# A change to a kernel

A Trainium2 kernel in raw Bass. Each change is traced through the code before it is run; then its result is given, and at the end why.

## The inputs

From the reference program:

~~~python
kernel_name = 'mk_vit_tower_d2_tok_img256_r4_0e9126'
~~~

The reference program's inputs, by name, type and shape:

~~~text
x: float32 [64, 64, 64, 3]
L0_tok_fc0_w: float32 [3, 32]
L0_tok_fc0_b: float32 [32]
L0_tok_ln0_g: float32 [32]
L0_tok_ln0_b: float32 [32]
L0_tok_w1r: float32 [4, 32, 32, 12, 12]
L0_tok_w1i: float32 [4, 32, 32, 12, 12]
L0_tok_w2r: float32 [4, 32, 32, 12, 12]
L0_tok_w2i: float32 [4, 32, 32, 12, 12]
L0_tok_conv_w: float32 [4, 32, 32]
L0_tok_conv_b: float32 [4, 32]
L0_tok_ln_g: float32 [4, 32]
L0_tok_ln_b: float32 [4, 32]
L0_tok_fc1_w: float32 [32, 128]
L0_tok_fc1_b: float32 [128]
L0_tok_fc2_w: float32 [128, 64]
L0_tok_fc2_b: float32 [64]
L0_tok_fc3_w: float32 [64, 1]
L0_tok_fc3_b: float32 [1]
L0_attn_Wqkv: float32 [64, 1536]
L0_attn_bqkv: float32 [1536]
L0_attn_W0: float32 [512, 64]
L0_attn_b0: float32 [64]
L0_ffn_W1: float32 [64, 256]
L0_ffn_b1: float32 [256]
L0_ffn_Wg: float32 [256, 8]
L0_ffn_bg: float32 [8]
L0_ffn_Wd: float32 [8, 256, 64]
L0_ffn_bd: float32 [8, 64]
L1_attn_E: float32 [64, 256]
L1_attn_Dx: float32 [256, 64]
L1_attn_Dy: float32 [256, 64]
L1_ffn_Wg: float32 [64, 8]
L1_ffn_bg: float32 [8]
L1_ffn_bias: float32 [8]
L1_ffn_W1: float32 [8, 64, 128]
L1_ffn_b1: float32 [8, 128]
L1_ffn_W2: float32 [8, 128, 64]
L1_ffn_b2: float32 [8, 64]
~~~

## The kernel

This version passes the check below. Parts that the changes do not touch are left out, as marked.

~~~python
from contextlib import ExitStack
import concourse.bass as bass
from concourse import mybir
import numpy as np
F32 = mybir.dt.float32
I32 = mybir.dt.int32
ALU = mybir.AluOpType
ACT = mybir.ActivationFunctionType
AX = mybir.AxisListType
IMGS, S, CH, CIN = 64, 64, 32, 3
LAYERS, M1, M2 = 4, 12, 12
GROUP, UNITS = 16, 2
GROUPS = IMGS // GROUP
UIMG = GROUP // UNITS
NA, NB = 4, 2
KX = 2 * M1
KQ = M2 // 4
STAGES = LAYERS + 1
NCH = S // 4
UCOLS = S * NA * CH
EPS = 1e-5
AX_EMBED, AX_ROWS, AX_A, AX_B, AX_MIX, AX_C = 1, 4, 4, 2, 3, 4
AX_FWD = AX_A + AX_B + AX_MIX
AX_MLP = 4
AX_STAGE0 = UNITS * (AX_EMBED + AX_ROWS + AX_FWD)
AX_LAYER = UNITS * (AX_C + AX_FWD)
AX_LAST = UNITS * AX_C
AX_GROUP = AX_STAGE0 + (LAYERS - 1) * AX_LAYER + AX_LAST + UNITS * AX_MLP
NEWTON_OPS = 9
LAG = 5
CUBIC = 3 / 8
CHUNKS_GROUP = STAGES * UNITS * NCH
START = 1
MLP_BLOCKS = NB * S // 8
FC1_GROUP = UNITS * MLP_BLOCKS * 2
FC2_GROUP = FC1_GROUP // 2
FC1, FC2 = 128, 64
TOK_DMAS = 4 * NB
def dft_tables():
    n = np.arange(S)
    ky = np.arange(M2)
# ... lines 42 to 45 left out
    fwd_re = np.zeros((2, S, 2, 2, KX))
    fwd_im = np.zeros((2, S, 2, 2, KX))
# ... lines 48 to 87 left out
def tokenizer(nc, t, tok, named):
    ctx = ExitStack()
    def sb(name, shape):
        return ctx.enter_context(nc.sbuf_tensor(name, shape, F32))
    def sem(name):
        return named.enter_context(nc.semaphore(name))
    with ctx:
        mix_scratch = nc.dram_tensor("mix_scratch", (LAYERS, 128, 4 * M1 * KQ * 2 * CH), F32, kind="Internal").ap()
        embw_scratch = nc.dram_tensor("embw_scratch", (97, 8 * NA * CH), F32, kind="Internal").ap()
        start_scratch = nc.dram_tensor("start_scratch", (2, 16), F32, kind="Internal").ap()
        y_scratch = nc.dram_tensor("y_scratch", (UNITS, KX * 2 * CH * 2 * UIMG * M2), F32, kind="Internal").ap()
        h = sb("h", [128, UNITS * NB * S * S])
        pix = sb("pix", [128, UCOLS])
        zq = sb("zq", [128, S * CH * NA // 2])
        mixw = sb("mixw", [128, 4 * M1 * KQ * 2 * CH])
        t_w = sb("t_w", [128, 2 * NB * 2 * M2 * CH])
        MODE = 4 * UIMG
        XC = KX * KQ * 2 * MODE
        xs = sb("xs", [128, XC + MODE])
        HN = NB * M2 * NA
        ys = t_w[:, 768:768 + M1 * HN]
        yn = t_w[:, 768 + M1 * HN:768 + 2 * M1 * HN]
        YC = 2 * 8 * KX * UIMG
        yd = sb("yd", [128, UNITS * YC])
        sq = sb("sq", [128, 2, 512])
        xn = sb("xn", [128, 2, 512])
        ssum = sb("ssum", [128, 4, 16])
        var = sb("var", [128, 4, 16])
        rstd = sb("rstd", [128, 4, 16])
        mhalf = sb("mhalf", [128, 16])
        eps = sb("eps", [128, 16])
        newton_w = sb("newton_w", [128, 4, 16])
        start = sb("start", [1, 24])
        fwd_w = sb("fwd_w", [128, 96])
        fwd_re = sb("fwd_re", [128, 96])
        fwd_im = sb("fwd_im", [128, 96])
        inv_r = sb("inv_r", [96, 128])
        inv_w = sb("inv_w", [128, 128])
        biasw = sb("biasw", [128, 2 * CH])
# ... lines 127 to 134 left out
        def xb_of(u):
            return yd[:, u * YC:u * YC + NA * S * CIN]
        def embw_of(u):
            return yd[0:97, u * YC + 2048:u * YC + 3072]
        def xt_of(u):
            return yd[0:97, u * YC + 1024:u * YC + 2048]
        main2 = [ctx.enter_context(nc.psum_tensor(f"main{i}", [128, 1024], F32)) for i in range(2)]
        tp2 = ctx.enter_context(nc.psum_tensor("tp", [128, 1024], F32))
        main = [main2[i // 2][:, 512 * (i % 2):512 * (i % 2) + 512] for i in range(4)]
        tp = [tp2[:, 512 * i:512 * i + 512] for i in range(2)]
        aux = [ctx.enter_context(nc.psum_tensor(f"aux{i}", [128, 512], F32)) for i in range(2)]
# ... lines 146 to 151 left out
        NRAW = CH * M1 * M2
        NK = NRAW // 2
# ... lines 154 to 165 left out
        with nc.Block() as block:
# ... lines 167 to 206 left out
            def _(dve):
                dve.memset(convw[:, :, :], 0.0).then_inc(p_zero, 1)
                dve.memset(f3w[:, :], 0.0).then_inc(p_zero, 1)
                dve.memset(biasw[:, :], 0.0).then_inc(p_zero, 1)
                dve.memset(dc[:, :, :], 0.0).then_inc(p_zero, 1)
                for j in range(2):
# ... lines 213 to 244 left out
                dve.tensor_tensor(embw_of(0).rearrange("p (m o) -> p m o", o=CH),
                                  mask.unsqueeze(2).to_broadcast([97, 32, CH]),
                                  aux[0][0:97, 0:CH].unsqueeze(1).to_broadcast([97, 32, CH]), ALU.mult).then_inc(p_done, 1)
                dve.wait_ge(p_pe, 2)
                for l in range(LAYERS):
# ... lines 250 to 254 left out
                def load(n):
                    for q, names in enumerate((("w1r", "w1i"), ("w1i", "w1r"), ("w2r", "w2i"), ("w2i", "w2r"))):
                        for v in range(2):
                            act.dma_start(raw[n % 2][v][32 * q:32 * q + 32, :],
                                          t["L0_tok_" + names[v]][n].rearrange("i o x y -> i (o x y)")).then_inc(p_raw[n % 2], 16)
# ... lines 260 to 271 left out
            def _(pe):
                pe.wait_ge(p_small, 16 * N_SMALL)
                pe.wait_ge(p_done, 2)
                pe.matmul(aux[0][0:97, 0:CH], spread, ecen, start=True, stop=True).then_inc(p_pe, 1)
                for l in range(LAYERS):
                    mm = pe.matmul(aux[1][:, 32 * l:32 * l + 32], cload[:, 128 * l:128 * l + 128], cmat,
                                   start=True, stop=True)
                mm.then_inc(p_pe, 1)
# ... lines 280 to 282 left out
        aux_full = [sem(f"aux_full{i}") for i in range(2)]
        aux_free = [sem(f"aux_free{i}") for i in range(2)]
        row_full = [sem(f"row_full{i}") for i in range(2)]
        row_free = [sem(f"row_free{i}") for i in range(2)]
        turn_full, turn_free = (sem(n) for n in ("turn_full", "turn_free"))
        mixw_in, xs_zero, y_ready, y_stored = (sem(n) for n in ("mixw_in", "xs_zero", "y_ready", "y_stored"))
        x_in = [sem(f"x_in{u}") for u in range(UNITS)]
        yd_in = [sem(f"yd_in{u}") for u in range(UNITS)]
        fc1_full, g1_done, fc2_full, g2_done, tok_out = (
            sem(n) for n in ("fc1_full", "g1_done", "fc2_full", "g2_done", "tok_out"))
        hv = h[:, :].rearrange("p (u n w) -> p u n w", u=UNITS, w=S)
        pv = pix[:, :].rearrange("p (c a r) -> p c a r", r=S, a=NA)
        zv = zq[:, :].rearrange("p (r a d e i) -> p r a d e i", r=S // 2, a=NA, d=2, e=2)
        tv = t_w[:, :].rearrange("p (j b s k c) -> p j b s k c", j=2, b=NB, s=2, k=M2)
        mv = mixw[:, :].rearrange("p (f s x y n) -> p f s x y n", f=2, s=2, x=M1, y=KQ)
        xv = xs[:, 0:XC].rearrange("p (x n b k a) -> p x n b k a", x=KX, n=2 * KQ, b=NB, k=4)
        yv = ys.rearrange("p (x b k a) -> p x b k a", x=M1, b=NB, a=NA)
        ydv = yd[0:96, :].rearrange("p (u o s n a) -> p u o s n a", u=UNITS, o=CH // 2, s=2, a=NA)
        def tok_of(u):
            return (pix[:, 4096:8192] if u == 0 else zq[:, :]).rearrange("p (k r b w) -> p k r b w", k=8, r=4, b=NB)
        def base_of(g, s, u, l=None):
            if l is not None:
                return (g * CHUNKS_GROUP + l * (UNITS * NCH) + (START + (UNITS + u) * NCH),
                        g * AX_GROUP + l * AX_LAYER + (START + AX_STAGE0 + u * (AX_LAYER // 2)))
            chunks = g * CHUNKS_GROUP + (START + (s * UNITS + u) * NCH)
            if s == 0:
                return chunks, g * AX_GROUP + (START + u * (AX_STAGE0 // 2))
            done = AX_STAGE0 + (s - 1) * AX_LAYER
            return chunks, g * AX_GROUP + (START + done + u * (AX_C if s == LAYERS else AX_LAYER // 2))
        def turn_of(g, u, l):
            return g * ((LAYERS - 1) * UNITS * NCH) + l * (UNITS * NCH) + (START + u * NCH)
        def after(n, c, depth):
            return n + max(0, c - depth + 1)
        def pe_aux(pe, j, n):
            pe.wait_ge(aux_free[j], n)
        def pe_embed(pe, g, u):
            _, n = base_of(g, 0, u)
            pe.wait_ge(x_in[u], (g + 1) * ((UIMG + 1) * 16))
            for j in range(2):
                pe_aux(pe, j, n)
                for i in range(4):
                    o = (4 * j + i) * 96
                    mm = pe.transpose(aux[j][0:96, 128 * i:128 * i + 128], xb_of(u)[:, o:o + 96], ident[:, :])
                mm.then_inc(aux_full[j], 1)
            for j in range(2):
                pe.wait_ge(aux_free[j], n + 1)
        def pe_inverse(pe, g, s, u, l):
            _, n = base_of(g, s, u, l)
            stage = l if l is not None else s - 1
            pe.wait_ge(yd_in[u], (g * LAYERS + stage + 1) * 16)
            for k in range(2 * AX_C):
                j, a, e = k % 2, k // 2, k % 2
                pe_aux(pe, j, n + k // 2)
                for i in range(8):
                    for half in range(2):
                        mm = pe.matmul(aux[j][64 * half:64 * half + 48, 64 * i:64 * i + 64], ydv[:, u, 8 * e + i, :, :, a].rearrange("p s n -> p (s n)"),
                                       inv_r[:, 64 * half:64 * half + 64], start=True, stop=True, skip_group_check=True)
                mm.then_inc(aux_full[j], 1)
            for j in range(2):
                pe.wait_ge(aux_free[j], n + AX_C)
        def pe_main(pe, g, s, u, l):
            m, _ = base_of(g, s, u, l)
            layer = l if l is not None else s - 1
            turns = l is not None
            for c in range(NCH + LAG + (1 if turns else 0)):
                if c < NCH:
# ... lines 349 to 353 left out
                    else:
                        if c % 2 == 0:
                            for half in range(2):
                                rows = slice(64 * half, 64 * half + 48)
                                pe.wait_ge(main_free, after(m, c + half, 6))
                                pe.matmul(wide[(c + half) % 6][:, :], inv_w[rows, :], zq[rows, 256 * c:256 * c + 512],
                                          start=True, stop=False)
# ... lines 361 to 380 left out
        def pe_forward(pe, g, s, u, l):
            m, n = base_of(g, s, u, l)
            if s == 0:
# ... lines 384 to 386 left out
                for k in range(4 * AX_ROWS):
# ... lines 388 to 390 left out
                    else:
                        pe.wait_ge(row_free[j], rows + k // 4)
                    for i in range(4):
                        mm = pe.transpose((aux if first else tp)[j][:, 128 * i:128 * i + 128],
                                          h[:, (u * S + 4 * k + i) * 128:(u * S + 4 * k + i) * 128 + 128], ident[:, :])
                    mm.then_inc(aux_full[j] if first else row_full[j], 1)
                n = n + AX_ROWS
                for j in range(2):
                    pe.wait_ge(aux_free[j], n)
                    pe.wait_ge(row_free[j], rows + AX_ROWS)
            else:
                n = n + AX_C
                pe.wait_ge(turn_free, turn_of(g, u, l) + NCH)
            for k in range(2 * AX_A):
                j, ap, c0 = k % 2, k // 4, 8 * (k % 4)
                pe_aux(pe, j, n + k // 2)
                for i in range(8):
                    mm = pe.matmul(aux[j][:, 48 * i:48 * i + 96],
                                   pv[:, c0 + i, 2 * ap:2 * ap + 2, :].rearrange("p a r -> p (a r)"),
                                   fwd_w[:, :], start=True, stop=True, skip_group_check=True)
                mm.then_inc(aux_full[j], 1)
            n = n + AX_A
            for j in range(2):
                pe.wait_ge(aux_free[j], n)
            if u == 0:
                pe.wait_ge(mixw_in, (g * LAYERS + (0 if s == 0 else (l + 1)) + 1) * 16)
            for k in range(2 * AX_B):
                j, ap, b = k % 2, k // 2, k % 2
                pe_aux(pe, j, n + k // 2)
                for y in range(KQ):
                    for part, table in enumerate((fwd_re, fwd_im)):
                        mm = pe.matmul(aux[j][:, 96 * y:96 * y + 96], tv[:, ap, b, part, 4 * y:4 * y + 4].rearrange("p k c -> p (k c)"),
                                       table[:, :], start=(part == 0), stop=(part == 1), skip_group_check=True)
                mm.then_inc(aux_full[j], 1)
            n = n + AX_B
            for j in range(2):
                pe.wait_ge(aux_free[j], n)
            for k in range(2 * AX_MIX):
                j, y, x0 = k % 2, k // 2, M1 // 2 * (k % 2)
                pe_aux(pe, j, n + k // 2)
                for x in range(M1 // 2):
                    for part in range(2):
                        for half in range(2):
                            at = (((half * M1 + x0 + x) * KQ + y) * 2 + part) * MODE
                            flat = k == 0 and x == 0 and half == 0
                            mm = pe.matmul(aux[j][64 * half:64 * half + 64, MODE * x:MODE * x + 2 * MODE],
                                           mv[:, half, part, x0 + x, y, :], xs[:, at:at + 2 * MODE],
                                           start=(part == 0), stop=(part == 1 and not flat), skip_group_check=True)
                    if k == 0 and x == 0:
                        mm = pe.matmul(aux[j][0:64, 0:MODE], biasw[:, :],
                                       dc[:, 0, :] if s == 0 else dc[:, bass.ds(l + 1, 1), :].rearrange("p l n -> p (l n)"), start=False, stop=True, skip_group_check=True)
                mm.then_inc(aux_full[j], 1)
        def g1_of(k):
            flat = pix[:, 0:2048] if k % 2 == 0 else t_w[:, 0:2048]
            return flat.rearrange("p (j n) -> p j n", j=NA)
        def g2_of(k):
            flat = (pix[:, 2048:3072], pix[:, 3072:4096],
                    sq[:, :, :].rearrange("p j n -> p (j n)"), xn[:, :, :].rearrange("p j n -> p (j n)"))[k % 4]
            return flat.rearrange("p (j n) -> p j n", j=2)
        def mlp_base(g, u):
            return (g * AX_GROUP + (START + AX_GROUP - (UNITS - u) * AX_MLP),
                    g * FC1_GROUP + (START + u * (FC1_GROUP // 2)),
                    g * FC2_GROUP + (START + u * (FC2_GROUP // 2)))
        def pe_mlp(pe, g, u):
            n, f1, f2 = mlp_base(g, u)
# ... lines 456 to 459 left out
            for k in range(MLP_BLOCKS + 2):
# ... lines 461 to 478 left out
                if k >= 3 and k % 2:
# ... lines 480 to 483 left out
                    for i in range(4):
                        mm = pe.matmul(aux[j][32 * i:32 * i + 32, :], f3w[:, :], g2_of(d - 1 + i // 2)[:, i % 2, :],
                                       start=True, stop=True)
                    mm.then_inc(aux_full[j], 1)
        def copy(eng, j, out, in_):
            return eng.tensor_copy(out, in_) if j == 0 else eng.copy(out, in_)
        def drain_embed(eng, j, g, u):
            _, n = base_of(g, 0, u)
            if u == 0:
                eng.wait_ge(tok_out, g * (UNITS * TOK_DMAS * 16) + 16)
            eng.wait_ge(aux_full[j], n + 1)
            copy(eng, j, xt_of(u)[0:96, 512 * j:512 * j + 512], aux[j][0:96, :]).then_inc(aux_free[j], 1)
        def drain_inverse(eng, j, g, s, u, l):
            _, n = base_of(g, s, u, l)
            for k in range(j, 2 * AX_C, 2):
                a, e = k // 2, k % 2
                eng.wait_ge(aux_full[j], n + (k // 2 + 1))
                copy(eng, j, zv[0:112, :, a, :, e, :],
                     aux[j][0:112, :].rearrange("p (i d r) -> p r d i", i=8, d=2)).then_inc(aux_free[j], 1)
        def drain_forward(eng, j, g, s, u, l):
            _, n = base_of(g, s, u, l)
            fwd = (g * (LAYERS * UNITS) + (0 if s == 0 else l * UNITS + UNITS) + u)
            if s == 0:
                n = n + AX_EMBED
                for k in range(j, 4 * AX_ROWS, 2):
                    first = k % 4 < 2
                    if first:
                        eng.wait_ge(aux_full[j], n + (k // 4 + 1))
                    else:
                        eng.wait_ge(row_full[j], (g * UNITS + u) * AX_ROWS + (START + k // 4 + 1))
                    copy(eng, j, pv[:, :, :, 4 * k:4 * k + 4].rearrange("p c a r -> p a c r"),
                         (aux if first else tp)[j][:, :].rearrange("p (r a c) -> p a c r", r=4, a=NA)).then_inc(
                             aux_free[j] if first else row_free[j], 1)
                n = n + AX_ROWS
            else:
                n = n + AX_C
            eng.wait_ge(y_stored, fwd * 128 + 16)
            for k in range(j, 2 * AX_A, 2):
                ap, c0 = k // 4, 8 * (k % 4)
                eng.wait_ge(aux_full[j], n + (k // 2 + 1))
                out = tv[:, ap, :, :, :, c0:c0 + 8].rearrange("p b s k c -> p (b s k) c")
                copy(eng, j, out, aux[j][:, 0:384].rearrange("p (c n) -> p n c", c=8)).then_inc(aux_free[j], 1)
            n = n + AX_A
            for k in range(j, 2 * AX_B, 2):
                ap, b = k // 2, k % 2
                eng.wait_ge(aux_full[j], n + (k // 2 + 1))
                for ky in range(4):
                    rows = slice(32 * ky, 32 * ky + 32)
                    out = xv[rows, :, :, b, ky, 2 * ap:2 * ap + 2].rearrange("p x n a -> p n a x")
                    ins = copy(eng, j, out, aux[j][rows, 0:288].rearrange("p (n a x) -> p n a x", n=2 * KQ, a=2))
                ins.then_inc(aux_free[j], 1)
            n = n + AX_B
            for k in range(j, 2 * AX_MIX, 2):
                y, x0 = k // 2, M1 // 2 * (k % 2)
                eng.wait_ge(aux_full[j], n + (k // 2 + 1))
                copy(eng, j, yv[:, x0:x0 + M1 // 2, :, 4 * y:4 * y + 4, :].rearrange("p x b k a -> p (x b) (k a)"),
                     aux[j][:, 0:192].rearrange("p (m z) -> p m z", z=4 * NA)).then_inc(aux_free[j], 1)
            if j == 0:
                eng.wait_ge(aux_free[0], n + AX_MIX)
                eng.wait_ge(aux_free[1], n + AX_MIX)
                eng.tensor_scalar(yn, ys, -1.0, None, ALU.mult).then_inc(y_ready, 1)
        def dve_newton(dve, m, c):
            v, y, w = (x[:, 2:4, :].rearrange("p k n -> p (k n)") for x in (var, rstd, newton_w))
            done = (m - START) * NEWTON_OPS + (START + (c // 4) * 4 * NEWTON_OPS)
            dve.wait_ge(red_done, m + c + 1)
            dve.tensor_scalar(v, ssum[:, 2:4, :].rearrange("p k n -> p (k n)"), EPS / CUBIC ** 2, None, ALU.add).then_inc(newton, 4)
            dve.wait_ge(main_free, after(m, c, 4))
            dve.wait_ge(newton, done + 4)
            dve.tensor_scalar(y.bitcast(I32), v.bitcast(I32), -0.5, float(0x5f3759df), ALU.mult, ALU.add).then_inc(newton, 4)
            dve.wait_ge(newton, done + 8)
            dve.tensor_tensor(w, y, y, ALU.mult).then_inc(newton, 4)
            dve.wait_ge(newton, done + 12)
            dve.tensor_tensor(w, w, v, ALU.mult).then_inc(newton, 4)
            dve.wait_ge(newton, done + 16)
            dve.scalar_tensor_tensor(out=w, in0=w, scalar=-10 / 3, in1=w, op0=ALU.add, op1=ALU.mult).then_inc(newton, 4)
            dve.wait_ge(newton, done + 20)
            dve.scalar_tensor_tensor(out=y, in0=w, scalar=5.0, in1=y, op0=ALU.add, op1=ALU.mult).then_inc(newton, 4)
            dve.wait_ge(newton, done + 24)
            dve.scalar_tensor_tensor(out=w, in0=y, scalar=-0.5 * CUBIC ** 2, in1=y, op0=ALU.mult, op1=ALU.mult).then_inc(newton, 4)
            dve.wait_ge(newton, done + 28)
            dve.tensor_tensor(w, w, v, ALU.mult).then_inc(newton, 4)
            dve.wait_ge(newton, done + 32)
            dve.scalar_tensor_tensor(out=y, in0=w, scalar=1.5, in1=y, op0=ALU.add, op1=ALU.mult).then_inc(newton, 4)
        def wait_rstd(dve, m, c):
            if c % 4 < 2:
                dve.wait_ge(rstd_done, m + 4 * (c // 4) + 2 * (c % 4 + 1))
            else:
                dve.wait_ge(newton, (m - START) * NEWTON_OPS + (START + (c // 4 + 1) * 4 * NEWTON_OPS))
        def dve_main(dve, g, s, u, l):
            m, _ = base_of(g, s, u, l)
            def scale(d):
                wait_rstd(dve, m, d)
                dve.wait_ge(tp_full, after(m, d, 2))
                dve.tensor_tensor(xn[:, d % 2, :].rearrange("p (n c) -> p n c", c=CH),
                                  wide[d % 6][:, :].rearrange("p (n c) -> p n c", c=CH),
                                  rstd[:, d % 4, :].unsqueeze(2).to_broadcast([128, 16, CH]),
                                  ALU.mult).then_inc(main_free, 1)
# ... lines 581 to 592 left out
        def act_main(act, g, s, u, l):
# ... lines 594 to 597 left out
            for c in range(NCH + LAG + (1 if turns else 0)):
# ... lines 599 to 616 left out
                if turns and c > LAG:
                    d = c - LAG - 1
                    act.wait_ge(turn_full, turn_of(g, u, l) + d + 1)
                    act.copy(pv[:, :, :, 4 * d:4 * d + 4].rearrange("p c a r -> p a c r"),
                             tp[1][:, :].rearrange("p (r a c) -> p a c r", r=4, a=NA)).then_inc(turn_free, 1)
        def pool_main(pool, g, s, u, l):
            m, _ = base_of(g, s, u, l)
            for c in range(NCH):
                if c % 4 < 2:
                    pool.wait_ge(red_done, m + c + 1)
                    pool.tensor_tensor(var[:, c % 4, :], ssum[:, c % 4, :], eps[:, :], ALU.add).then_inc(var_done, 2)
                    pool.wait_ge(var_done, m + 4 * (c // 4) + 2 * (c % 4 + 1))
                    pool.wait_ge(main_free, after(m, c, 4))
                    pool.tensor_tensor(rstd[:, c % 4, :], var[:, c % 4, :], mhalf[:, :], ALU.pow).then_inc(rstd_done, 2)
# ... lines 631 to 643 left out
        def dve_mlp(dve, g, u):
            n = g * AX_GROUP + (START + AX_GROUP - (UNITS - u) * AX_MLP)
            for k in range(2 * AX_MLP):
                j = k % 2
                dve.wait_ge(aux_full[j], n + (k // 2 + 1))
                dve.tensor_scalar(tok_of(u)[:, k].rearrange("p r b w -> p (r b w)"), aux[j][:, :], fb[:, 2:3], None,
                                  ALU.add).then_inc(aux_free[j], 1)
        def sp_x(sp, g, u):
            for b in range(NB):
                for a in range(NA):
                    img = g * GROUP + (u * UIMG + b * NA + a)
                    sp.dma_start(xb_of(u)[b:128:2, :].rearrange("r (k a n) -> r a k n", k=8, a=NA)[:, a],
                                 t["x"][bass.ds(img, 1)].rearrange("a r (k w) c -> r (a k) (w c)", k=8)).then_inc(x_in[u], 16)
            sp.dma_start(embw_of(u), embw_scratch).then_inc(x_in[u], 16)
        def sp_spectrum(sp, g, s, u, l):
            fwd = (g * (LAYERS * UNITS) + (0 if s == 0 else l * UNITS + UNITS) + u)
            sp.wait_ge(y_ready, fwd + 1)
            for half in range(2):
                for ro, ri, src in ((0, 0, ys), (0, 1, yn), (1, 0, ys), (1, 1, ys)):
                    part = ri if ro == 0 else 1 - ri
                    rows = 64 * half + 32 * part
                    dst = y_scratch[u].rearrange("(f x r o s m) -> f r s o x m", f=2, x=M1, r=2, o=CH, s=2)[half, ri, ro]
                    sp.dma_start(dst, src[rows:rows + 32, :].rearrange("o (x m) -> o x m", x=M1)).then_inc(y_stored, 16)
            sp.wait_ge(y_stored, fwd * 128 + 144)
            sp.dma_start(yd[0:96, u * YC:(u + 1) * YC], y_scratch[u].rearrange("(p n) -> p n", p=96)).then_inc(yd_in[u], 16)
        def sp_mixw(sp, layer):
            sp.dma_start(mixw[:, :], mix_scratch[bass.ds(layer, 1)].rearrange("a p n -> (a p) n")).then_inc(mixw_in, 16)
        def sp_tok(sp, g, u):
            n = g * AX_GROUP + (START + AX_GROUP - (UNITS - u) * AX_MLP)
            for j in range(2):
                sp.wait_ge(aux_free[j], n + AX_MLP)
            for q in range(4):
                for b in range(NB):
                    k2, ap = q // 2, q % 2
                    img = g * GROUP + (u * UIMG + b * NA + 2 * ap)
                    sp.dma_start(tok[bass.ds(img, 2)].rearrange("i (k q r) w -> q i k r w", q=2, r=4)[k2],
                                 tok_of(u)[32 * q:32 * q + 2, :, :, b, :]).then_inc(tok_out, 16)
        def program(eng, embed, layer, last, mlp):
            with eng.Fori(0, GROUPS) as g:
                embed(g)
                with eng.Fori(0, LAYERS - 1) as l:
                    layer(g, l)
                last(g)
                mlp(g)
        with nc.Block() as block:
            @block.tensor
            def _(pe):
                def embed(g):
                    for u in range(UNITS):
                        pe_embed(pe, g, u)
                        pe_main(pe, g, 0, u, None)
                        pe_forward(pe, g, 0, u, None)
                def layer(g, l):
                    for u in range(UNITS):
                        pe_inverse(pe, g, 1, u, l)
                        pe_main(pe, g, 1, u, l)
                        pe_forward(pe, g, 1, u, l)
                def last(g):
                    for u in range(UNITS):
                        pe_inverse(pe, g, LAYERS, u, None)
                        pe_main(pe, g, LAYERS, u, None)
                def mlp(g):
                    for u in range(UNITS):
                        pe_mlp(pe, g, u)
                program(pe, embed, layer, last, mlp)
            def drains(eng, j, main_of, mlp_of):
                def embed(g):
                    for u in range(UNITS):
                        drain_embed(eng, j, g, u)
                        main_of(eng, g, 0, u, None)
                        drain_forward(eng, j, g, 0, u, None)
                def layer(g, l):
                    for u in range(UNITS):
                        drain_inverse(eng, j, g, 1, u, l)
                        main_of(eng, g, 1, u, l)
                        drain_forward(eng, j, g, 1, u, l)
                def last(g):
                    for u in range(UNITS):
                        drain_inverse(eng, j, g, LAYERS, u, None)
                        main_of(eng, g, LAYERS, u, None)
                def mlp(g):
                    for u in range(UNITS):
                        mlp_of(eng, g, u)
                program(eng, embed, layer, last, mlp)
            @block.vector
            def _(dve):
                dve.memset(xs[:, :], 0.0).then_inc(xs_zero, 1)
                for i, counter in enumerate((*aux_full, *aux_free, *row_full, *row_free, turn_full, turn_free, main_full, main_free, sq_full, red_done, var_done, rstd_done, newton,
                                             tp_full, tp_free, fc1_full, g1_done, fc2_full, g2_done)):
                    dve.memset(start[:, i:i + 1], 0.0).then_inc(counter, START)
                dve.wait_ge(xs_zero, 1)
                drains(dve, 0, dve_main, dve_mlp)
            @block.scalar
            def _(act):
                for k in range(4):
                    act.wait_ge(p_store[k], 64 * LAYERS)
                act.dma_start(mixw[:, :], mix_scratch[0]).then_inc(mixw_in, 16)
                act.wait_ge(xs_zero, 1)
                drains(act, 1, act_main, act_mlp)
            @block.gpsimd
            def _(pool):
                def one(s):
                    def f(g, l=None):
                        for u in range(UNITS):
                            pool_main(pool, g, s, u, l)
                    return f
                program(pool, one(0), one(1), one(LAYERS), lambda g: None)
# ... lines 751 to 770 left out
N_SMALL = 16 + NA * (1 + 2 + 2 * LAYERS + 1) + 4
TOK, D = IMGS * S, S
NT = TOK // 128
HEADS = 8
HP = HEADS // 2
QW = D * HEADS
HID, NE = 256, 8
NST = 256
ED = 128
DECAY, L1_EPS = 0.97, 1e-12
PADN = 96
def block_tables():
    f = np.float32
    s, q = np.meshgrid(np.arange(S), np.arange(S), indexing="ij")
    decay = np.where(s < q, DECAY ** np.maximum(q - 1 - s, 0), 0.0)
    return {
        "t_decay": np.concatenate([decay, decay]).astype(f),
        "t_diag": np.concatenate([np.eye(S)] * 2).astype(f),
        "t_rank": np.tile(np.arange(NE, 0, -1), (128, 1)).astype(f),
    }
def tables():
    return {**dft_tables(), **block_tables()}
def blocks(nc, t, tok, out, named):
    ctx = ExitStack()
    def sb(name, shape):
        return ctx.enter_context(nc.sbuf_tensor(name, shape, F32))
    def sems(tag, *names):
        return [named.enter_context(nc.semaphore(f"{tag}_{n}")) for n in names]
    with ctx:
# ... lines 800 to 828 left out
        ps = [ctx.enter_context(nc.psum_tensor(f"bank{i}", [128, 512], F32)) for i in range(8)]
# ... lines 830 to 877 left out
            def _(sp):
                sp.wait_ge(w_zero, 12)
                for dst, src in loads:
                    sp.dma_start(dst, src).then_inc(w_in, 16)
            @block.tensor
            def _(pe):
                pe.wait_ge(w_in, 16 * len(loads))
                for k in range(4):
                    pe.transpose(ps[0][0:64, 128 * k:128 * k + 128], rawd[:, k, :], ident[:, :])
                for k in range(2):
                    mm = pe.transpose(ps[1][:, 64 * k:64 * k + 64], rawe[:, 128 * k:128 * k + 128], ident[0:64, 0:64])
                mm.then_inc(w_pe, 1)
        s_sum, s_cen, s_sq, s_red, s_var, s_rstd, s_out, s_t, s_ev, s_add = sems(
            "norm", "sum", "cen", "sq", "red", "var", "rstd", "out", "t", "ev", "add")
        PARTS = 4
        def normalise(call, src, dst, residual=None, transpose=None):
# ... lines 894 to 898 left out
            with nc.Block() as block:
# ... lines 900 to 927 left out
                def _(act):
                    for k in range(parts):
                        i = slice(n * k, n * k + n)
                        act.wait_ge(s_cen, p0 + k + 1)
                        act.activation(sqr[:, i, :], cen[:, i, :], ACT.Square).then_inc(s_sq, 1)
                    if transpose is not None:
                        for k in range(1, NT // 4, 2):
                            act.wait_ge(s_t, t0 + k + 1)
                            act.copy(zt[0:64, 512 * k:512 * k + 512], ps[k][0:64, :]).then_inc(s_ev, 1)
                @block.gpsimd
                def _(pool):
                    for k in range(parts):
                        i = slice(n * k, n * k + n)
                        pool.wait_ge(s_red, p0 + k + 1)
                        pool.tensor_scalar(stat[:, 2, i], stat[:, 1, i], 1.0 / D, EPS, ALU.mult, ALU.add).then_inc(s_var, 1)
                        pool.wait_ge(s_var, p0 + k + 1)
                        pool.tensor_tensor(stat[:, 3, i], stat[:, 2, i], nhalf[:, i], ALU.pow).then_inc(s_rstd, 1)
                if transpose is not None:
                    @block.tensor
                    def _(pe):
                        for k in range(NT // 4):
                            pe.wait_ge(s_out, p0 + k // 2 + 1)
                            for i in range(4):
                                mm = pe.transpose(ps[k][0:64, 128 * i:128 * i + 128], dst[:, 4 * k + i, :], ident[:, :])
                            mm.then_inc(s_t, 1)
        normalise(0, hid, z, transpose=0)
        def project(pe, bank, section, hp, r0):
            first = section * TOK + r0
            for seg in range(3):
                m0 = -(-(first - seg) // 3)
                m1 = (first + 511 - seg) // 3 + 1
                at = 3 * m0 + seg - first
                w = (seg * HEADS + 2 * hp) * D
                mm = pe.matmul(bank[:, at:at + 3 * (m1 - m0 - 1) + 1:3], wqkv[:, w:w + 128], zt[:, m0:m1],
                               start=True, stop=True, skip_group_check=True)
            return mm
# ... lines 964 to 966 left out
        with nc.Block() as block:
            @block.tensor
            def _(pe):
                for n, (sec, hp, r) in enumerate(jobs):
                    if n >= 8:
                        pe.wait_ge((a_e0, a_e1)[n % 2], n // 2 - 3)
                    project(pe, ps[n % 8], sec, hp, r).then_inc(a_full, 1)
            @block.vector
            def _(dve):
                for n in range(0, len(jobs), 2):
                    sec, hp, r = jobs[n]
                    dve.wait_ge(a_full, n + 1)
                    dve.tensor_copy(qk[:, sec, hp, r:r + 512], ps[n % 8][:, :]).then_inc(a_e0, 1)
            @block.scalar
            def _(act):
                for n in range(1, len(jobs), 2):
                    sec, hp, r = jobs[n]
                    act.wait_ge(a_full, n + 1)
                    act.copy(qk[:, sec, hp, r:r + 512], ps[n % 8][:, :]).then_inc(a_e1, 1)
        c_full, c_max, c_sub, c_exp, c_sum, c_msk, c_dg, c_rc, c_at = sems(
            "sc", "full", "max", "sub", "exp", "sum", "msk", "dg", "rc", "at")
        NS_ = NT // 2 * 2
# ... lines 989 to 1039 left out
                        def v(k):
                            return gates[:, k, :].rearrange("p (j q i h) -> p q i j h", q=2, i=2, h=HP)[:, par, i]
# ... lines 1042 to 1044 left out
            def _(act):
                for n in range(NS_):
                    act.wait_ge(c_sub, n + 1)
                    act.activation(shifted[:, n % 4, :], shifted[:, n % 4, :], ACT.Exp, scale=float(D) ** -0.5).then_inc(c_exp, 1)
        v_full, v_sb, v_p, v_w, v_r, v_a = sems("v", "full", "sb", "p", "w", "r", "a")
        NCK = TOK // 512
# ... lines 1051 to 1053 left out
        with nc.Block() as block:
# ... lines 1055 to 1073 left out
            def _(act):
                for c in range(NCK):
                    for hp in range(HP):
                        act.wait_ge(v_full, HP * c + hp + 1)
                        if c >= 2:
                            act.wait_ge(v_p, 4 * (c - 1))
                        act.copy(vt[:, c % 2, hp, :], ps[hp][:, :]).then_inc(v_sb, 1)
            @block.vector
            def _(dve):
# ... lines 1083 to 1118 left out
        def combine(dve, s_y, banks, bias, weights, s_b, s_w, s_r, s_a):
            def half(n, at, width=512):
                return big[:, 1, at + 1024 * (n % 2):at + 1024 * (n % 2) + width]
            def summed(n):
                return big[:, 1, 14336 + 64 * (n % 2):14336 + 64 * (n % 2) + 64]
            for n in range(NT + 3):
                if n < NT:
                    dve.wait_ge(s_y, n + 1)
                    if n >= 2:
                        dve.wait_ge(s_w, n - 1)
                    dve.tensor_tensor(half(n, 12288), banks[n % 4][:, :], bias, ALU.add).then_inc(s_b, 1)
                if 1 <= n <= NT:
                    d = n - 1
# ... lines 1132 to 1138 left out
                if 2 <= n <= NT + 1:
                    d = n - 2
                    dve.wait_ge(s_w, d + 1)
                    if d >= 2:
                        dve.wait_ge(s_a, d - 1)
                    dve.tensor_reduce(summed(d), half(d, 12800).rearrange("p (e d) -> p d e", d=D), AX.X, ALU.add).then_inc(s_r, 1)
                if n >= 3:
                    d = n - 3
# ... lines 1147 to 1153 left out
        with nc.Block() as block:
            @block.tensor
            def _(pe):
                for n in range(16):
# ... lines 1158 to 1160 left out
                    pe.matmul(ps[n % 4][:, :], w1[:, 128 * k:128 * k + 128], zt[:, 512 * c:512 * c + 512],
                              start=True, stop=True).then_inc(f_full, 1)
                pe.wait_ge(f_h, 16)
                for n in range(NT):
# ... lines 1165 to 1180 left out
            def _(act):
                for n in range(16):
                    act.wait_ge(f_full, n + 1)
                    act.activation(ht[:, n % 2, 512 * (n // 2):512 * (n // 2) + 512], ps[n % 4][:, :], ACT.Gelu).then_inc(f_h, 1)
                act.wait_ge(f_gt, 6)
                act.activation(ex, ex, ACT.Exp).then_inc(f_exp, 1)
# ... lines 1187 to 1216 left out
        with nc.Block() as block:
            @block.tensor
            def _(pe):
                for n in range(16):
# ... lines 1221 to 1223 left out
                    pe.matmul(ps[n % 4][:, :], dxt[:, 128 * k:128 * k + 128], zt[:, 512 * c:512 * c + 512],
                              start=True, stop=True).then_inc(r_full, 1)
                for c in range(8):
                    pe.wait_ge(r_x, 2 * c + 2)
# ... lines 1228 to 1234 left out
            def _(act):
                for n in range(16):
                    act.wait_ge(r_full, n + 1)
                    act.activation(rt[:, n % 2, 512 * (n // 2):512 * (n // 2) + 512], ps[n % 4][:, :], ACT.Relu).then_inc(r_x, 1)
                for c in range(8):
                    act.wait_ge(r_rf, c + 1)
                    act.copy(rb[:, 512 * c:512 * c + 512], ps[4 + c % 4][:, :]).then_inc(r_rs, 1)
            @block.vector
            def _(dve):
# ... lines 1244 to 1268 left out
        with nc.Block() as block:
# ... lines 1270 to 1290 left out
            def _(dve):
                for c in range(NT // 8):
                    dve.wait_ge(g_full, c + 1)
                    dve.tensor_tensor(gm[:, 8 * c:8 * c + 8, :], ps[c][:, :].rearrange("p (i t) -> p i t", t=S),
                                      decay[:, :].unsqueeze(1).to_broadcast([128, 8, S]), ALU.mult).then_inc(g_m, 1)
                for b in range(2):
                    for c in range(NT // 8):
                        dve.wait_ge(g_a, (NT // 8) * b + c + 1)
                        rows = slice(64 * b, 64 * b + 64)
                        dve.tensor_copy(z[rows, 8 * c:8 * c + 8, :], ps[4 + c][rows, :].rearrange("p (i d) -> p i d", d=D)).then_inc(g_ev, 1)
        normalise(4, z, lv, transpose=3)
        y_full, y_y, y_v, y_ev = sems("y", "full", "y", "v", "ev")
        yt = big[:, 0, 0:2 * TOK].rearrange("p (k n) -> p k n", k=2)
        with nc.Block() as block:
            @block.tensor
            def _(pe):
                for n in range(16):
# ... lines 1308 to 1310 left out
                    pe.matmul(ps[n % 4][:, :], dyt[:, 128 * k:128 * k + 128], zt[:, 512 * c:512 * c + 512],
                              start=True, stop=True).then_inc(y_full, 1)
                for n in range(NT):
                    pe.wait_ge(y_y, 2 * (n // 4) + 2)
# ... lines 1315 to 1322 left out
            def _(dve):
                for n in range(16):
                    dve.wait_ge(y_full, n + 1)
                    k, c = n % 2, slice(512 * (n // 2), 512 * (n // 2) + 512)
                    dve.scalar_tensor_tensor(out=yt[:, k, c], in0=ps[n % 4][:, :], scalar=0.0, in1=xt[:, k, c],
                                             op0=ALU.max, op1=ALU.mult).then_inc(y_y, 1)
            @block.scalar
            def _(act):
                for n in range(NT // 4):
                    act.wait_ge(y_v, n + 1)
                    act.copy(z[:, 4 * n:4 * n + 4, :],
                             ps[4 + n % 4][:, 0:400].rearrange("p (i d) -> p i d", i=4)[:, :, 0:D]).then_inc(y_ev, 1)
# ... lines 1335 to 1340 left out
        with nc.Block() as block:
            @block.tensor
            def _(pe):
# ... lines 1344 to 1351 left out
                for c in range(NCK + 1):
                    if c < NCK:
                        for e in range(NE):
# ... lines 1355 to 1357 left out
                            pe.matmul(ps[n % 4][:, :], x1[:, ED * e:ED * e + ED], zt[:, 512 * c:512 * c + 512],
                                      start=True, stop=True).then_inc(e_full, 1)
                    if c >= 1:
                        for i in range(4):
# ... lines 1362 to 1372 left out
            def _(act):
                act.wait_ge(e_gt, 14)
                act.activation(stat[:, 3, :], stat[:, 2, :], ACT.Exp).then_inc(e_exp, 1)
                for n in range(NE * NCK):
                    c, e = n // NE, n % NE
                    act.wait_ge(e_full, n + 1)
                    if c >= 2:
                        act.wait_ge(e_y, 4 * (c - 1))
                    act.activation(eh[:, c % 2, e, :], ps[n % 4][:, :], ACT.Relu).then_inc(e_h, 1)
# ... lines 1382 to 1415 left out
            def _(sp):
                for c in range(NT // 8):
                    sp.wait_ge(e_a, 8 * c + 8)
                    sp.dma_start(out.rearrange("(i b) r w -> (b r) i w", b=2)[:, 8 * c:8 * c + 8, :],
                                 hid[:, 8 * c:8 * c + 8, :]).then_inc(e_out, 16)
                sp.wait_ge(e_out, 16 * (NT // 8))
def build(nc, t, out):
    tok = nc.dram_tensor("tok", (IMGS, S, S), F32, kind="Internal").ap()
    with ExitStack() as named:
        tokenizer(nc, t, tok, named)
        blocks(nc, t, tok, out, named)
_INS = ['x', 'L0_tok_fc0_w', 'L0_tok_fc0_b', 'L0_tok_ln0_g', 'L0_tok_ln0_b', 'L0_tok_w1r', 'L0_tok_w1i', 'L0_tok_w2r',
# ... lines 1428 to 1432 left out
def kernel(**inputs):
# ... lines 1434 to 1441 left out
    for name, a in given.items():
        arrays[f"in_{name}"] = a
        t[name] = nc.dram_tensor(f"in_{name}", a.shape, _mybir.dt.from_np(a.dtype), kind="ExternalInput").ap()
    out = nc.dram_tensor("out", (IMGS, S, S), F32, kind="ExternalOutput").ap()
# ... lines 1446 to 1449 left out
~~~

## The check

Each version is built for the chip and then run in the instruction-level simulator with its race detector on. The run must end, and the outputs must be finite and agree with the reference within bounds. A version can fail by a data race, a semaphore race, a deadlock, NaN or inf, wrong values, a read of memory that it has not written, or a refusal by the build. The simulator fills memory that was never written with NaN and refuses most reads of bytes that still belong to an earlier tile.

## Change 1, to the kernel above

~~~diff
--- before.py
+++ after.py
@@ -19,7 +19,7 @@
 NCH = S // 4
 UCOLS = S * NA * CH
 EPS = 1e-5
-AX_EMBED, AX_ROWS, AX_A, AX_B, AX_MIX, AX_C = 1, 4, 4, 2, 3, 4
+AX_EMBED, AX_ROWS, AX_A, AX_B, AX_MIX, AX_C = 1, 4, 4, 3, 3, 4
 AX_FWD = AX_A + AX_B + AX_MIX
 AX_MLP = 4
 AX_STAGE0 = UNITS * (AX_EMBED + AX_ROWS + AX_FWD)
@@ -102,8 +102,8 @@
         mixw = sb("mixw", [128, 4 * M1 * KQ * 2 * CH])
         t_w = sb("t_w", [128, 2 * NB * 2 * M2 * CH])
         MODE = 4 * UIMG
-        XC = KX * KQ * 2 * MODE
-        xs = sb("xs", [128, XC + MODE])
+        XC = 2 * KX * MODE
+        xs = sb("xs", [128, KQ * (XC + MODE)])
         HN = NB * M2 * NA
         ys = t_w[:, 768:768 + M1 * HN]
         yn = t_w[:, 768 + M1 * HN:768 + 2 * M1 * HN]
@@ -295,7 +295,7 @@
         zv = zq[:, :].rearrange("p (r a d e i) -> p r a d e i", r=S // 2, a=NA, d=2, e=2)
         tv = t_w[:, :].rearrange("p (j b s k c) -> p j b s k c", j=2, b=NB, s=2, k=M2)
         mv = mixw[:, :].rearrange("p (f s x y n) -> p f s x y n", f=2, s=2, x=M1, y=KQ)
-        xv = xs[:, 0:XC].rearrange("p (x n b k a) -> p x n b k a", x=KX, n=2 * KQ, b=NB, k=4)
+        xv = xs[:, :].rearrange("p (y n) -> p y n", y=KQ)[:, :, 0:XC].rearrange("p y (s x b k a) -> p y s x b k a", s=2, x=KX, b=NB, k=4)
         yv = ys.rearrange("p (x b k a) -> p x b k a", x=M1, b=NB, a=NA)
         ydv = yd[0:96, :].rearrange("p (u o s n a) -> p u o s n a", u=UNITS, o=CH // 2, s=2, a=NA)
         def tok_of(u):
@@ -311,6 +311,10 @@
             return chunks, g * AX_GROUP + (START + done + u * (AX_C if s == LAYERS else AX_LAYER // 2))
         def turn_of(g, u, l):
             return g * ((LAYERS - 1) * UNITS * NCH) + l * (UNITS * NCH) + (START + u * NCH)
+        def mix_bank(k):
+            return (main[0], main[1], main[2], main[3], tp[0], tp[1])[k]
+        def row_bank(y, b):
+            return ((main[2], main[3]), tp, aux)[y][b]
         def after(n, c, depth):
             return n + max(0, c - depth + 1)
         def pe_aux(pe, j, n):
@@ -405,39 +409,41 @@
                 j, ap, c0 = k % 2, k // 4, 8 * (k % 4)
                 pe_aux(pe, j, n + k // 2)
                 for i in range(8):
-                    mm = pe.matmul(aux[j][:, 48 * i:48 * i + 96],
+                    mm = pe.matmul(main[j][:, 48 * i:48 * i + 96],
                                    pv[:, c0 + i, 2 * ap:2 * ap + 2, :].rearrange("p a r -> p (a r)"),
                                    fwd_w[:, :], start=True, stop=True, skip_group_check=True)
                 mm.then_inc(aux_full[j], 1)
+            done = n
             n = n + AX_A
-            for j in range(2):
-                pe.wait_ge(aux_free[j], n)
+            for y in range(KQ):
+                for b in range(NB):
+                    rows = row_bank(y, b)[:, 0:192].rearrange("p (s a n) -> p s a n", s=2, a=2)
+                    for ap in range(2):
+                        if y == 0 and b == 0:
+                            for j in range(2):
+                                pe.wait_ge(aux_free[j], done + AX_A // 2 * (ap + 1))
+                        for part, table in enumerate((fwd_re, fwd_im)):
+                            mm = pe.matmul(rows[:, :, ap, :], tv[:, ap, b, part, 4 * y:4 * y + 4].rearrange("p k c -> p (k c)"),
+                                           table[:, :], start=(part == 0), stop=(part == 1), skip_group_check=True)
+                    mm.then_inc(aux_full[b], 1)
             if u == 0:
                 pe.wait_ge(mixw_in, (g * LAYERS + (0 if s == 0 else (l + 1)) + 1) * 16)
-            for k in range(2 * AX_B):
-                j, ap, b = k % 2, k // 2, k % 2
-                pe_aux(pe, j, n + k // 2)
-                for y in range(KQ):
-                    for part, table in enumerate((fwd_re, fwd_im)):
-                        mm = pe.matmul(aux[j][:, 96 * y:96 * y + 96], tv[:, ap, b, part, 4 * y:4 * y + 4].rearrange("p k c -> p (k c)"),
-                                       table[:, :], start=(part == 0), stop=(part == 1), skip_group_check=True)
-                mm.then_inc(aux_full[j], 1)
-            n = n + AX_B
-            for j in range(2):
-                pe.wait_ge(aux_free[j], n)
             for k in range(2 * AX_MIX):
                 j, y, x0 = k % 2, k // 2, M1 // 2 * (k % 2)
-                pe_aux(pe, j, n + k // 2)
+                bank = mix_bank(k)
+                if j == 0:
+                    for b in range(NB):
+                        pe.wait_ge(aux_free[b], n + y + 1)
                 for x in range(M1 // 2):
                     for part in range(2):
                         for half in range(2):
-                            at = (((half * M1 + x0 + x) * KQ + y) * 2 + part) * MODE
+                            at = y * (XC + MODE) + (part * KX + half * M1 + x0 + x) * MODE
                             flat = k == 0 and x == 0 and half == 0
-                            mm = pe.matmul(aux[j][64 * half:64 * half + 64, MODE * x:MODE * x + 2 * MODE],
+                            mm = pe.matmul(bank[64 * half:64 * half + 64, MODE * x:MODE * x + 2 * MODE],
                                            mv[:, half, part, x0 + x, y, :], xs[:, at:at + 2 * MODE],
                                            start=(part == 0), stop=(part == 1 and not flat), skip_group_check=True)
                     if k == 0 and x == 0:
-                        mm = pe.matmul(aux[j][0:64, 0:MODE], biasw[:, :],
+                        mm = pe.matmul(bank[0:64, 0:MODE], biasw[:, :],
                                        dc[:, 0, :] if s == 0 else dc[:, bass.ds(l + 1, 1), :].rearrange("p l n -> p (l n)"), start=False, stop=True, skip_group_check=True)
                 mm.then_inc(aux_full[j], 1)
         def g1_of(k):
@@ -522,22 +528,21 @@
                 ap, c0 = k // 4, 8 * (k % 4)
                 eng.wait_ge(aux_full[j], n + (k // 2 + 1))
                 out = tv[:, ap, :, :, :, c0:c0 + 8].rearrange("p b s k c -> p (b s k) c")
-                copy(eng, j, out, aux[j][:, 0:384].rearrange("p (c n) -> p n c", c=8)).then_inc(aux_free[j], 1)
+                copy(eng, j, out, main[j][:, 0:384].rearrange("p (c n) -> p n c", c=8)).then_inc(aux_free[j], 1)
             n = n + AX_A
-            for k in range(j, 2 * AX_B, 2):
-                ap, b = k // 2, k % 2
-                eng.wait_ge(aux_full[j], n + (k // 2 + 1))
+            for y in range(KQ):
+                eng.wait_ge(aux_full[j], n + y + 1)
                 for ky in range(4):
                     rows = slice(32 * ky, 32 * ky + 32)
-                    out = xv[rows, :, :, b, ky, 2 * ap:2 * ap + 2].rearrange("p x n a -> p n a x")
-                    ins = copy(eng, j, out, aux[j][rows, 0:288].rearrange("p (n a x) -> p n a x", n=2 * KQ, a=2))
+                    ins = copy(eng, j, xv[rows, y, :, :, j, ky, :].rearrange("p s x a -> p s a x"),
+                               row_bank(y, j)[rows, 0:192].rearrange("p (s a x) -> p s a x", s=2, a=NA))
                 ins.then_inc(aux_free[j], 1)
             n = n + AX_B
             for k in range(j, 2 * AX_MIX, 2):
                 y, x0 = k // 2, M1 // 2 * (k % 2)
                 eng.wait_ge(aux_full[j], n + (k // 2 + 1))
                 copy(eng, j, yv[:, x0:x0 + M1 // 2, :, 4 * y:4 * y + 4, :].rearrange("p x b k a -> p (x b) (k a)"),
-                     aux[j][:, 0:192].rearrange("p (m z) -> p m z", z=4 * NA)).then_inc(aux_free[j], 1)
+                     mix_bank(k)[:, 0:192].rearrange("p (m z) -> p m z", z=4 * NA)).then_inc(aux_free[j], 1)
             if j == 0:
                 eng.wait_ge(aux_free[0], n + AX_MIX)
                 eng.wait_ge(aux_free[1], n + AX_MIX)
~~~

### Trace

1. The diff in its order.
- `AX_B` goes 2 to 3, which shifts every `aux_full`/`aux_free` target.
- `XC` becomes `2 * KX * MODE`, and `xs` grows to `KQ * (XC + MODE)` columns.
- `xv` is re-viewed as (y, s, x, b, k, a).
- New helpers `mix_bank` (main 0..3, tp 0..1) and `row_bank` (main 2..3, tp, aux).
- `pe_forward`: stage A writes `main[j]`. Stage B loops y, b, ap into `row_bank`, with two early waits. The mix writes `mix_bank(k)`, reads `xs` at a new `at`, and waits once per y.
- `drain_forward`: the three matching drains.

2. Sizes. `MODE` = 4*8 = 32, `KX` = 24, `KQ` = 3. Old `xs`: 24*3*2*32 + 32 = 4640 columns. New: `XC` = 1536, 3*(1536+32) = 4704. That is 256 bytes more per partition; the total cannot be formed from the printed lines and the growth is small.
The split gives a = 1536/(2*24*2*4) = 4 = `NA`, as needed.
`dve.memset(xs[:, :], 0.0)` covers all 4704 columns, and both drains follow `xs_zero`, so the three pads are written.

3. Counts. Does every unit move each aux semaphore by 4+3+3 in the forward?
- A: k = 0..7, four increments per j.
- B: `mm.then_inc(aux_full[b], 1)` stands inside b and after ap, so three per b. Each drain loops y = 0..2 and increments `aux_free[j]` once per y, after four copies.
- Mix: k = 0..5, three per j.
`AX_FWD` = 10 agrees, and `base_of`, `mlp_base` and `sp_tok` take the names symbolically. In the drain, n advances by 4 and then by `AX_B` = 3. On the PE, n stops after A, and the mix wait `n + y + 1` names exactly the B drain of that y. Counts agree. Each `aux_full` is raised by the PE alone after the start memset; `aux_free[0]` by DVE and `aux_free[1]` by ACT. No wait can be met by another engine's increment.

4. Stage A in `main[0]` and `main[1]`. For k = 2 the wait is `aux_free[0] >= n + 1`, met by the copy of k = 0 from `main[0]`. For i = 7 the columns are 336..431, within 512. Drain and matmul both use `main[j]`.
Is `main` free at k = 0? It served `pe_main`, whose body is partly left out, as are the lines defining `wide`. In printed lines, `scale` reads `wide[d % 6]` on DVE into `xn` and increments `main_free`. In stage 0 the PE then waits `aux_free` and `row_free` after the row drains, which DVE and ACT issue after their main loops. The Trainium skill's PSUM page states that those two queues are strict FIFO, but queue order alone is not taken as completion. The data chain is stronger: the last chunk's scaling comes before its update of `h`, and the row transposes read `h`. In the layer path `turn_free` at +NCH closes the same chain, since the last turn follows the last `h` write. Most of the exact waits inside `pe_main` are unseen; nothing printed breaks the chain.

5. Stage B's start. `done` is n before A. For y = 0, b = 0, ap = 0 the wait is done + 2 on both semaphores: drains k = 0..3, all with `ap = k // 4` = 0. So `tv[:, 0]` is complete. For ap = 1 the wait is done + 4, completing `tv[:, 1]`. Later y and b come after those waits in PE order. DVE and ACT may be writing `tv[:, 1]` while the PE reads `tv[:, 0]`: columns 1536.. against 0..1535, disjoint.

6. Stage B's output. `row_bank(y, b)[:, 0:192]` is (s=2, a=2, n=48), and `rows[:, :, ap, :]` is 2 runs of 48 at step 96, 96 elements against the table's 96 columns. Is that 3-D output legal? It lies in one bank with partition dim 128 and element steps, which the hardware pattern can express. The moving operand is 2-D, so a builder check on equal ranks is conceivable but no printed line shows one; a strided output is already used in `project`.
Flags: for ap = 1 `start=True` clears the bank's bits, not data. Group ap = 0 has already had both parts, and ap = 1 touches other columns, so no sum is lost.

7. Column order. The table is (s, a pair, x). A column lands at s*96 + ap*48 + a'*24 + x. The drain reads `(s a x)` with a = 4: s*96 + a*24 + x, a = 2*ap + a'. Equal. Its output is `xv[rows, y, :, :, j, ky, :]` reordered to p s a x, with b = j, the engine draining bank b. Three free dims on both sides, rows starting at 0, 32, 64, 96. Correct.

8. Mix reads. `at` = y*1568 + (part*24 + half*12 + x0 + x)*32. In `xv`, s is the outer index of a block and x the next, step 32: the same address. Last: 2*1568 + 47*32 = 4640, read through 4704, the exact end. The doubled width therefore never leaves block y. Block y is complete once both `aux_free[b] >= n + y + 1`; odd k shares its y with the even k before it. Drains still writing blocks y+1 and y+2 touch other columns.

9. Bank reuse.
- B, y = 1 writes `tp`, y = 2 writes `aux`. In stage 0 the row drains were awaited for `aux` and `row_free` for `tp`; otherwise the `turn_free` wait covers `tp[1]` and, by the chain of step 4, `aux`, which `pe_main` uses too after the inverse drains. `tp[0]` feeds the `h` update that precedes the last turn, though that drain line is left out.
- Mix k = 0, 1 into `main[0..1]`: A drains complete at done + 4.
- k = 2, 3 into `main[2..3]`: row drains of y = 0 are under the n + 2 wait.
- k = 4, 5 into `tp`: row drains of y = 1 are under n + 3.
Six different mix banks mean no mix-to-mix reuse, so the dropped `pe_aux` is not missed. Meanwhile drains read banks the PE has left: no collision.

10. After the mix, does the next `pe_main` overwrite undrained main or tp? The next unit starts with `pe_embed` or `pe_inverse`, waiting `aux_free[j] >= n` with n equal to this unit's end: all three mix drains on both engines. Closed for u = 0 to 1, layer to layer, and into `last`.

11. `t_w` sharing. `ys` is `t_w[:, 768:1920]`, inside `tv`. Mix drains wait for mix matmuls, and the skill's tensor-engine page has matmuls complete in program order, so all B reads are over. The next A drain still waits `y_stored`. The bias matmul uses `bank`, k = 0, x = 0, rows 0..63, after part 1 of half 0; the half-1 start clears only other quadrants. The doubled outputs end at column 224 and each overrun is overwritten by the next x.

12. Deadlock: the PE waits only for drains whose `aux_full` it has already issued, and drains wait in the same order A, B by y, mix. No cycle.

13. Weighing. No fault follows from the printed lines. The riskiest new access is the mix write into `main` and `tp`, closed by `pe.wait_ge(aux_free[b], n + y + 1)` before and by the next unit's `pe_aux` after. What remains is the rank of the B output in the builder and the unseen waits of `pe_main`. The forecast is a pass.

Verdict before the run: it passes the check (chance of passing: 85 in 100).

### Result

The version passed the check.

## Why change 1 passed

A near version failed with a data race:

~~~text
RaceCondition: Single-core race (core 0)
READ(xs) without proper synchronization with prior op WRITE(xs) which is DVE instruction #181, but this READ is only synchronized with DVE instructions through #180.
Prior Instruction I-5004 : DVE TensorCopy wait:S[aux_full0]>=R[DVE_tmp_5001] out=[dt.float32@xs_set+64:[[4640, 32], [32, 2], [1, 4], [192, 24]]] in=[dt.float32@tp_set:[[1024, 32], [1, 192]]] 
Current Instruction I-850 :  PE Matmult out=[dt.float32@main0_set:[[1024, 64], [1, 64]]] in=[dt.float32@xs_set+32:[[4640, 128], [1, 64]], dt.float32@mixw_set+2304:[[9216, 128], [1, 64]]] start_tensor_calc=False stop_tensor_calc=False tile_size=(128, 64) tile_position=(0, 0) 
~~~

From that version to this one:

~~~diff
--- before.py
+++ after.py
@@ -103,6 +103,6 @@
         t_w = sb("t_w", [128, 2 * NB * 2 * M2 * CH])
         MODE = 4 * UIMG
-        XC = KX * KQ * 2 * MODE
-        xs = sb("xs", [128, XC + MODE])
+        XC = 2 * KX * MODE
+        xs = sb("xs", [128, KQ * (XC + MODE)])
         HN = NB * M2 * NA
         ys = t_w[:, 768:768 + M1 * HN]
@@ -296,5 +296,5 @@
         tv = t_w[:, :].rearrange("p (j b s k c) -> p j b s k c", j=2, b=NB, s=2, k=M2)
         mv = mixw[:, :].rearrange("p (f s x y n) -> p f s x y n", f=2, s=2, x=M1, y=KQ)
-        xv = xs[:, 0:XC].rearrange("p (x n b k a) -> p x n b k a", x=KX, n=2 * KQ, b=NB, k=4)
+        xv = xs[:, :].rearrange("p (y n) -> p y n", y=KQ)[:, :, 0:XC].rearrange("p y (s x b k a) -> p y s x b k a", s=2, x=KX, b=NB, k=4)
         yv = ys.rearrange("p (x b k a) -> p x b k a", x=M1, b=NB, a=NA)
         ydv = yd[0:96, :].rearrange("p (u o s n a) -> p u o s n a", u=UNITS, o=CH // 2, s=2, a=NA)
@@ -438,5 +438,5 @@
                     for part in range(2):
                         for half in range(2):
-                            at = (((half * M1 + x0 + x) * KQ + y) * 2 + part) * MODE
+                            at = y * (XC + MODE) + (part * KX + half * M1 + x0 + x) * MODE
                             flat = k == 0 and x == 0 and half == 0
                             mm = pe.matmul(bank[64 * half:64 * half + 64, MODE * x:MODE * x + 2 * MODE],
@@ -535,5 +535,5 @@
                 for ky in range(4):
                     rows = slice(32 * ky, 32 * ky + 32)
-                    ins = copy(eng, j, xv[rows, :, 2 * y:2 * y + 2, j, ky, :].rearrange("p x s a -> p s a x"),
+                    ins = copy(eng, j, xv[rows, y, :, :, j, ky, :].rearrange("p s x a -> p s a x"),
                                row_bank(y, j)[rows, 0:192].rearrange("p (s a x) -> p s a x", s=2, a=NA))
                 ins.then_inc(aux_free[j], 1)
~~~

The easiest place to break is the doubled-width mix read, `xs[:, at:at + 2 * MODE]`: it reads 64 columns where 32 carry the wanted operand. The mix waits once per y, `pe.wait_ge(aux_free[b], n + y + 1)`, while the drains of later y may still be writing `xs`.

The near version kept part and y interleaved inside each x. For x = 0, y = 0, part 1, `at` is 32, so the read covers columns 32..95. Columns 64..95 are n = 2: y = 1, s = 0. The message prints that pair: I-850 reads from `xs_set+32`, width 64, and I-5004 writes from `xs_set+64` out of `tp_set`, the y = 1 row bank. The y = 0 wait orders the read only through DVE #180; the write is #181.

The passing code gives each y its own block of 1536 + 32 = 1568 columns. With `at = y * (XC + MODE) + (part * KX + half * M1 + x0 + x) * MODE`, the last read of a block starts at offset 1504 and ends at 1568, in the pad that the opening memset zeroes. No read reaches block y + 1, so the wait for y suffices. The deciding rule, that a read must be ordered after an overlapping write, comes from the message; the overlap follows from the code.

On a chip. No chip run of this version is shown, and a pass in the simulator leaves that open.

The trace in hindsight. The forecast was right. Step 8 decided it: its addresses recount to 4640 and 4704, and the read stays inside block y, exactly what the near version lacked.

Step 11 is false in "each overrun is overwritten by the next x": x = 5 has no successor, and its columns 192..223 remain, outside the drain's `0:192`. Step 12 is false in "the PE waits only for drains": `pe_forward` also waits on `mixw_in`, raised by a DMA. Step 3 is false in "`aux_free[1]` by ACT": `dve_mlp` raises `aux_free[j]` for both values of j on DVE, so the statement holds for the embed, inverse and forward drains only.

The pass settles for the simulator the doubt in step 6 about the 3-D output, and the handover of `main` and `tp` in steps 4 and 9, which rested partly on left-out lines of `pe_main`.

To carry over. When one wait for a whole buffer is split into waits per block, check that reads wider than their useful data stay inside the block already waited for, including the last read into the pad.
